# A change to a kernel

A Trainium2 kernel in raw Bass. Each change is traced through the code before it is run; then its result is given, and at the end why.

## The inputs

From the reference program:

~~~python
kernel_name = 'mk_xattn_ffn_d1_seqx_r4_925c16'
~~~

The reference program's inputs, by name, type and shape:

~~~text
x: float32 [32, 128, 1024]
ctx_1024: float32 [32, 128, 256]
L0_xattn_Wq: float32 [128, 128]
L0_xattn_Wk: float32 [128, 128]
L0_xattn_Wv: float32 [128, 128]
L0_xattn_Wskip: float32 [128, 128]
L0_ffn_qweight: int32 [512, 1024]
L0_ffn_scales: float32 [1024, 1]
L0_ffn_zeros: float32 [1024, 1]
L0_ffn_bias: float32 [1024]
~~~

## The kernel

This version passes the check below. Parts that the changes do not touch are left out, as marked.

~~~python
import numpy as np
import concourse.bass as bass
from concourse import mybir
from contextlib import ExitStack
F32 = mybir.dt.float32
F32R = mybir.dt.float32r
F16 = mybir.dt.float16
I32 = mybir.dt.int32
ALU = mybir.AluOpType
ACT = mybir.ActivationFunctionType
AX = mybir.AxisListType
def xattn_ffn_program(nc, x, ctx_in, wq, wk, wv, wskip, qweight, scales, zeros, bias, out):
    B, C, N = x.shape
    M = ctx_in.shape[2]
    OUT = qweight.shape[1]
    P = nc.NUM_PARTITIONS
    HALF = 512
    HALVES = N // HALF
    NT = N // P
    MT = M // P
    CHUNKS = 4
    TPC = NT // CHUNKS
    KT = N // P
    QT = qweight.shape[0] // P
    ZT = OUT // P
    EPS = 1e-5
    XN_SCALE = 1024.0
    P_SCALE = 2.0 ** 14
    V_TOP = 2.0 ** 15
    TINY = 1e-10
    SM_SCALE = 1.0 / float(np.sqrt(np.float32(C)))
    ZP_TERM, BIAS_IN, SEEDS = 8, 10, 11
    ROUND = float(2 ** 23)
    es = ExitStack()
    with es:
        def sb(name, shape, dt=F32):
            return es.enter_context(nc.sbuf_tensor("sb_" + name, shape, dt))
        def pb(name, shape, dt=F32):
            return es.enter_context(nc.psum_tensor("ps_" + name, shape, dt))
        def sem(name):
            return es.enter_context(nc.semaphore("s_" + name))
# ... lines 42 to 44 left out
        KEY, VAL, SKIP = range(3)
        proj = sb("proj", [C, 3, C])
        wsum, wmax, rw, w_inv = (sb(n, [C, 1]) for n in ("wsum", "wmax", "rw", "w_inv"))
        ident = sb("ident", [P, P])
# ... lines 49 to 51 left out
        nib_sb = sb("nib", [P, 2, OUT], I32)
        wf = sb("wf", [P, KT, OUT], F16)
        scale_row = sb("scale_row", [P, OUT])
        zp_sb = sb("zp", [P, 15, ZT])
        zp_small = sb("zp_small", [P, ZT], mybir.dt.uint32)
        seed_src = sb("seed_src", [P, ZT, 4, 32])
        seed_row = sb("seed_row", [P, OUT], F32R)
        seed_l = sb("seed_l", [P, 2, P], F32R)
        rs3 = sb("rs3", [P, 2, 2], F32R)
        x_sb = sb("x", [P, 4, N])
        ctx_sb = sb("ctx", [P, 2, M])
# ... lines 63 to 67 left out
        k_hi, k_lo = (sb(n, [P, 2, M], F32R) for n in ("k_hi", "k_lo"))
# ... lines 69 to 87 left out
        ps_o = [pb(f"o{k}", [P, HALF]) for k in range(HALVES)]
        ps_kv = pb("kv", [P, 2 * M])
        ps_y = [pb(f"y{k}", [P, HALF]) for k in range(HALVES)]
        ps_m = pb("m", [P, HALF])
        x_loaded, ctx_loaded, stored = sems("x_loaded", 4), sems("ctx_loaded", 2), sems("stored", 2)
        wkq_loaded, wvs_loaded = sem("wkq_loaded"), sem("wvs_loaded")
        q_loaded, row_loaded, zs_loaded = sems("q_loaded", QT), sem("row_loaded"), sem("zs_loaded")
        ident_made, ident_zero = sem("ident_made"), sem("ident_zero")
        w_step, w_scaled, proj_done, proj_kept = sem("w_step"), sem("w_scaled"), sem("proj_done"), sem("proj_kept")
        key_done, key_kept, k0_done, xchi0_done, xclo0_done = (sem(n) for n in ("key", "key_kept", "k0", "xchi0", "xclo0"))
        khi_done, klo_done = sem("khi"), sem("klo")
        nib_done, wf_done, zp_step = sem("nib_done"), sem("wf_done"), sem("zp_step")
        src_done, rows_turned, rows_done, seed_made = sem("src"), sem("rows_turned"), sem("rows"), sem("seed_made")
        st1_done, mv1_done, ve1_done, rstd1_done = (sem(n) for n in ("st1", "mv1", "ve1", "rstd1"))
        xc_done, xchi_done, xclo_done = (sem(n) for n in ("xc", "xchi", "xclo"))
        amax_done, kv_done, t_step, kvhi_done, kvlo_done = (sem(n) for n in ("amax", "kv", "t_step", "kvhi", "kvlo"))
        scores_done, max_done, exp_done = sems("scores", CHUNKS), sems("max", CHUNKS), sems("exp", CHUNKS)
# ... lines 105 to 112 left out
        def ran(b, back=0):
            return 0 <= b - back < B
        def nth(k, slots, per=16):
            return (k // slots + 1) * per
        def run_steps(step):
            for t in range(-2, B + 3):
                step(t)
        block = es.enter_context(nc.Block())
        @block.sync
        def _(sp):
# ... lines 123 to 179 left out
                    turn_probs(b, 1)
                if ran(a):
                    turn_xn(a)
            run_steps(step)
            for par in range(2):
                sp.wait_ge(stored[par], 32 * (B // 2))
        @block.gpsimd
        def _(pool):
# ... lines 188 to 192 left out
                               base=0, pattern=[[-1, P]], channel_multiplier=1).then_inc(ident_made, 1)
            pool.wait_ge(ident_made, 2)
            pool.memset(seed_l[:, :, :].bitcast(F32), 0.0).then_inc(seed_made, 1)
            pool.wait_ge(seed_made, 1)
            for k in (2, 3):
                pool.memset(seed_l[32 * k:32 * k + 1, :, :].bitcast(F32), 1.0).then_inc(seed_made, 1)
            pool.wait_ge(seed_made, 3)
            def write_out(c, h):
# ... lines 201 to 206 left out
            def normalise(b, j):
                pool.wait_ge(rsum_done[j], b + 1)
                for t in range(TPC):
                    last = pool.tensor_scalar(prob[:, j, t, :], prob[:, j, t, :], rsum[:, j, t:t + 1], P_SCALE,
                                              ALU.mult, ALU.mult)
                last.then_inc(norm_done[j], 1)
            def inverse_std1(m):
                pool.wait_ge(ve1_done, m + 1)
                if ran(m, 2):
                    pool.wait_ge(kvlo_done, m - 1)
                pool.tensor_tensor(rstd1[:, m % 2:m % 2 + 1], ve1[:, :], neg_half[:, :],
                                   ALU.pow).then_inc(rstd1_done, 1)
            def centred_lo(n, h):
                if h == 0:
                    pool.wait_ge(xchi_done, n)
                cols = slice(h * HALF, (h + 1) * HALF)
                last = pool.tensor_tensor(xc_lo[:, n % 3, cols], xc[:, cols], xc_hi[:, n % 3, cols].bitcast(F32),
                                          ALU.subtract)
                if h == HALVES - 1:
                    last.then_inc(xclo_done, 1)
            def inverse_std2(a):
                pool.wait_ge(ve2_done, a + 1)
                if ran(a, 1):
                    pool.wait_ge(xn_done, a)
                pool.tensor_tensor(rstd2[:, :], ve2[:, :], neg_half[:, :], ALU.pow).then_inc(rstd2_done, 1)
                pool.wait_ge(rstd2_done, a + 1)
                pool.tensor_scalar(nb2[:, :], mv2[:, 0:1], rstd2[:, :], -1.0, ALU.mult,
                                   ALU.mult).then_inc(nb2_done, 1)
            def split_row_sum(a):
                par = a % 2
                pool.wait_ge(xn_done, a + 1)
                if ran(a, 2):
                    pool.wait_ge(rs_loaded[par], nth(a - 2, 2, 48))
                pool.tensor_copy(rs3[:, par, 0:1], rs2[:, :]).then_inc(rshi_done, 1)
                pool.wait_ge(rshi_done, a + 1)
                pool.tensor_tensor(rs3[:, par, 1:2], rs2[:, :], rs3[:, par, 0:1].bitcast(F32),
                                   ALU.subtract).then_inc(rs3_done, 1)
            def xn_low(a):
                pool.wait_ge(xnhi_done, a + 1)
                for k in (0, KT // 2):
                    last = pool.tensor_tensor(xn_lo[:, k:k + KT // 2, :], xn[:, k:k + KT // 2, :],
                                              xn_hi[:, k:k + KT // 2, :], ALU.subtract)
                last.then_inc(xnlo_done, 1)
            def step(t):
                m, n, b, a, c = t + 2, t + 1, t, t - 1, t - 3
                if ran(c):
                    write_out(c, 0)
                    write_out(c, 1)
                if ran(b):
                    normalise(b, 0)
                if ran(m):
                    inverse_std1(m)
                if ran(n) and n > 0:
                    centred_lo(n, 0)
                if ran(b):
                    normalise(b, 1)
                    normalise(b, 2)
                if ran(n) and n > 0:
                    centred_lo(n, 1)
                if ran(a):
                    inverse_std2(a)
                if ran(b):
                    normalise(b, 3)
                if ran(a):
                    split_row_sum(a)
                    xn_low(a)
            run_steps(step)
        @block.scalar
        def _(act):
            for dst, src in ((wk_sb, wk), (wq_sb, wq)):
                act.dma_start(dst[:, :], src).then_inc(wkq_loaded, 16)
            for k, src in ((0, zeros), (1, scales), (BIAS_IN, bias)):
                act.dma_start(zp_sb[:, k, :], src.rearrange("a (p t) -> (a p) t", t=ZT)).then_inc(zs_loaded, 16)
            def keep_projections():
                act.wait_ge(proj_done, 2)
                for k in (VAL, SKIP):
                    act.activation(proj[:, k, :], ps_m[:, (k - VAL) * C:(k - VAL + 1) * C], ACT.Copy,
                                   scale=(1.0, -1.0)[k - VAL]).then_inc(proj_kept, 1)
            def centre(n):
                act.wait_ge(mv1_done, n + 1)
                if ran(n, 1):
                    act.wait_ge(xclo_done, n)
                act.activation(xc[:, :], x_sb[:, n % 4, :], ACT.Identity, bias=mv1[:, 0:1],
                               scale=-1.0).then_inc(xc_done, 1)
            def centred_hi(n):
                act.wait_ge(xc_done, n + 1)
                if ran(n, 3):
                    act.wait_ge(attn_done[1], n - 2)
                act.activation(xc_hi[:, n % 3, :], xc[:, :], ACT.Copy).then_inc(xchi_done, 1)
            def first_centred_hi(h):
                cols = slice(h * HALF, (h + 1) * HALF)
                act.wait_ge(xc_done, 1)
                act.activation(xc_hi[:, 0, cols], xc[:, cols], ACT.Copy).then_inc(xchi0_done, 1)
            def keys_hi(n):
# ... lines 301 to 303 left out
                    act.activation(k_hi[:, 0, :], ps_o[1][:, 0:M], ACT.Copy,
                                   scale=rstd1[:, 0:1]).then_inc(khi_done, 1)
                    return
                act.wait_ge(kv_done, n + 1)
                act.wait_ge(rstd1_done, n + 1)
                if ran(n, 2):
                    act.wait_ge(scores_done[3], n - 1)
                act.activation(k_hi[:, n % 2, :], ps_kv[:, 0:M], ACT.Copy,
                               scale=rstd1[:, n % 2:n % 2 + 1]).then_inc(khi_done, 1)
            def values_hi(n):
                act.wait_ge(t_step, 4 * (n + 1))
                act.wait_ge(kv_done, n + 1)
                if ran(n, 3):
                    act.wait_ge(attn_done[1], n - 2)
                act.activation(wsk_hi[:, n % 3, :], proj[:, SKIP, :], ACT.Copy, scale=sk_scale[:, :])
                act.activation(v_hi[:, n % 3, :], ps_kv[:, M:2 * M], ACT.Copy,
                               scale=v_scale[:, :]).then_inc(kvhi_done, 1)
            def exps(b, j):
                act.wait_ge(max_done[j], b + 1)
                if ran(b, 1):
                    act.wait_ge(plo_done[j // 2], b)
                for t in range(TPC):
                    done = act.activation(prob[:, j, t, :], ps_e[j % 2][:, t, :], ACT.Exp,
                                          bias=neg_max[:, j, t:t + 1], accum_out=esum[:, j, t:t + 1])
                done.then_inc(exp_done[j], 1)
            def probs_hi(b, h):
                act.wait_ge(norm_done[2 * h], b + 1)
                act.wait_ge(norm_done[2 * h + 1], b + 1)
                if ran(b, 1):
                    act.wait_ge(pt_loaded[h], 32 * b)
                act.activation(p_hi[:, h, :, :].rearrange("n k (t m) -> n k t m", m=P),
                               prob[:, 2 * h:2 * h + 2, :, :].rearrange("n j t (k m) -> n k (j t) m", m=P),
                               ACT.Copy).then_inc(phi_done[h], 1)
            def apply_norm2(a):
                act.wait_ge(nb2_done, a + 1)
                if ran(a, 1):
                    act.wait_ge(xnlo_done, a)
                    act.wait_ge(rs3_done, a)
                act.activation(xn[:, :, :].rearrange("c (t e) r -> c t e r", e=2),
                               x1[:, a % 3, :].rearrange("c (t r e) -> c t e r", e=2, r=P),
                               ACT.Identity, bias=nb2[:, :], scale=rstd2[:, :],
                               accum_out=rs2[:, :]).then_inc(xn_done, 1)
            def xn_high(a):
                act.wait_ge(xn_done, a + 1)
                if ran(a, 1):
                    act.wait_ge(xnt_loaded[(a - 1) % 2], nth(a - 1, 2, 32))
                act.activation(xn_hi[:, :, :], xn[:, :, :], ACT.Copy).then_inc(xnhi_done, 1)
            def unpack(k):
                act.wait_ge(nib_done, k + 1)
                act.activation(wf[:, 2 * k, :], nib_sb[:, k % 2, :], ACT.Copy, scale=1.0 / XN_SCALE)
                act.activation(wf[:, 2 * k + 1, :], q_sb[:, k, :], ACT.Copy,
                               scale=1.0 / XN_SCALE).then_inc(wf_done, 1)
            def step(t):
                n, b, a = t + 1, t, t - 1
                if n == 0:
                    centre(0)
                    first_centred_hi(0)
                    keys_hi(0)
                    first_centred_hi(1)
                    keep_projections()
                    values_hi(0)
                elif ran(n):
                    centre(n)
                if ran(b):
                    exps(b, 0)
                if t == 2:
                    unpack(3)
                if ran(n) and n > 0:
                    keys_hi(n)
                    values_hi(n)
                    centred_hi(n)
                if ran(b):
                    exps(b, 1)
                if t in (0, 1):
                    unpack(2 * t)
                if ran(b):
                    exps(b, 2)
                    probs_hi(b, 0)
                    exps(b, 3)
                if ran(a):
                    apply_norm2(a)
                if ran(b):
                    probs_hi(b, 1)
                if ran(a):
                    xn_high(a)
                if t == 0:
                    unpack(1)
            run_steps(step)
        @block.vector
        def _(dve):
            def scale_weights():
# ... lines 395 to 405 left out
            def stats1(m, h):
                if h == 0:
                    dve.wait_ge(x_loaded[m % 4], nth(m, 4))
                last = dve.bn_stats(st1[:, h, :], x_sb[:, m % 4, h * HALF:(h + 1) * HALF])
                if h == HALVES - 1:
                    last.then_inc(st1_done, 1)
            def aggregate1(m):
                dve.wait_ge(st1_done, m + 1)
                if ran(m, 1):
                    dve.wait_ge(xc_done, m)
                dve.bn_aggr(mv1[:, :], st1[:, :, :]).then_inc(mv1_done, 1)
            def variance1(m):
                dve.wait_ge(mv1_done, m + 1)
                if ran(m, 1):
                    dve.wait_ge(rstd1_done, m)
                dve.tensor_scalar(ve1[:, :], mv1[:, 1:2], EPS, 1.0, ALU.add, ALU.mult).then_inc(ve1_done, 1)
            def context_max(m):
                dve.wait_ge(ctx_loaded[m % 2], nth(m, 2))
                if ran(m, 2):
                    dve.wait_ge(kv_done, m - 1)
                dve.tensor_reduce(amax[:, m % 2:m % 2 + 1], ctx_sb[:, m % 2, :], AX.X, ALU.max,
                                  apply_absolute_value=True).then_inc(amax_done, 1)
# ... lines 428 to 439 left out
            def keep_key():
                dve.wait_ge(key_done, 1)
                dve.tensor_scalar(proj[:, KEY, :], ps_o[0][:, 0:C], -SM_SCALE, None, ALU.mult).then_inc(key_kept, 1)
            def first_centred_lo(h):
                cols = slice(h * HALF, (h + 1) * HALF)
                dve.wait_ge(xchi0_done, h + 1)
                done = dve.tensor_tensor(xc_lo[:, 0, cols], xc[:, cols], xc_hi[:, 0, cols].bitcast(F32), ALU.subtract)
                done.then_inc((xclo0_done, xclo_done)[h], 1)
            def keys_lo(n):
                src = ps_kv if n else ps_o[1]
                dve.wait_ge(khi_done, n + 1)
                dve.scalar_tensor_tensor(k_lo[:, n % 2, :], src[:, 0:M], rstd1[:, n % 2:n % 2 + 1],
                                         k_hi[:, n % 2, :].bitcast(F32), ALU.mult, ALU.subtract).then_inc(klo_done, 1)
            def values_lo(n):
                dve.wait_ge(kvhi_done, n + 1)
                dve.scalar_tensor_tensor(wsk_lo[:, n % 3, :], proj[:, SKIP, :], sk_scale[:, :],
                                         wsk_hi[:, n % 3, :].bitcast(F32), ALU.mult, ALU.subtract)
                dve.scalar_tensor_tensor(v_lo[:, n % 3, :], ps_kv[:, M:2 * M], v_scale[:, :],
                                         v_hi[:, n % 3, :], ALU.mult, ALU.subtract).then_inc(kvlo_done, 1)
            def row_max(b, j):
                dve.wait_ge(scores_done[j], b + 1)
                dve.tensor_reduce(neg_max[:, j, :], ps_e[j % 2][:, :, :], AX.X, ALU.max,
                                  negate=True).then_inc(max_done[j], 1)
            def invert(b, j):
                dve.wait_ge(exp_done[j], b + 1)
                dve.reciprocal(rsum[:, j, :], esum[:, j, :]).then_inc(rsum_done[j], 1)
            def probs_lo(b, h):
                dve.wait_ge(phi_done[h], b + 1)
                dve.tensor_tensor(p_lo[:, h, :, :].rearrange("n k (t m) -> n k t m", m=P),
                                  prob[:, 2 * h:2 * h + 2, :, :].rearrange("n j t (k m) -> n k (j t) m", m=P),
                                  p_hi[:, h, :, :].rearrange("n k (t m) -> n k t m", m=P),
                                  ALU.subtract).then_inc(plo_done[h], 1)
            def residual(a, h):
                cols = slice(h * HALF, (h + 1) * HALF)
                dve.wait_ge(attn_done[h], a + 1)
                if ran(a, 3) and h == 0:
                    dve.wait_ge(out_done[1], a - 2)
                dve.scalar_tensor_tensor(x1[:, a % 3, cols], ps_o[h][:, :], o_scale[:, a % 3:a % 3 + 1],
                                         x_sb[:, a % 4, cols], ALU.mult, ALU.add).then_inc(x1_done[h], 1)
            def stats2(a, h):
                dve.wait_ge(x1_done[h], a + 1)
                last = dve.bn_stats(st2[:, h, :], x1[:, a % 3, h * HALF:(h + 1) * HALF])
                if h == HALVES - 1:
                    last.then_inc(st2_done, 1)
# ... lines 484 to 491 left out
            def scale_product(q, h):
                dve.wait_ge(y_done[h], q + 1)
                if ran(q, 1):
                    dve.wait_ge(out_done[h], q)
                elif h == 0:
                    dve.wait_ge(row_loaded, 16)
                dve.tensor_tensor(prod[:, h, :], ps_y[h][:, :], scale_row[:, h * HALF:(h + 1) * HALF],
                                  ALU.mult).then_inc(prod_done[h], 1)
            def nibbles(k):
                dve.wait_ge(q_loaded[k], 16)
                if k >= 2:
                    dve.wait_ge(wf_done, k - 1)
                dve.tensor_scalar(nib_sb[:, k % 2, :], q_sb[:, k, :], 15, None, ALU.bitwise_and)
                dve.tensor_scalar(q_sb[:, k, :], q_sb[:, k, :], 4, 15, ALU.logical_shift_right,
                                  ALU.bitwise_and).then_inc(nib_done, 1)
            zp_count = [0]
            def link(ins):
                zp_count[0] += 1
                ins.then_inc(zp_step, 1)
                dve.wait_ge(zp_step, zp_count[0])
            def cut(hi, lo, v):
                link(dve.tensor_scalar(hi.bitcast(I32), v.bitcast(I32), -4096, None, ALU.bitwise_and))
                link(dve.tensor_tensor(lo, v, hi, ALU.subtract))
            z, s, recip, quot, qh, ql, sh, sl, rem, tmp = (zp_sb[:, k, :] for k in range(10))
            def zero_point_quotient():
                dve.wait_ge(zs_loaded, 48)
                link(dve.reciprocal(recip, s))
                link(dve.tensor_tensor(quot, z, recip, ALU.mult))
                cut(qh, ql, quot)
                cut(sh, sl, s)
                for n, (u, v) in enumerate(((qh, sh), (qh, sl), (ql, sh), (ql, sl))):
                    link(dve.tensor_tensor(tmp, u, v, ALU.mult))
                    link(dve.tensor_tensor(rem, z if n == 0 else rem, tmp, ALU.subtract))
                link(dve.tensor_tensor(tmp, rem, recip, ALU.mult))
                link(dve.tensor_tensor(quot, quot, tmp, ALU.add))
            def zero_point_factor():
                link(dve.scalar_tensor_tensor(qh, quot, -1.0, quot, ALU.mult, ALU.max))
                link(dve.tensor_scalar(zp_small[:, :], qh, ROUND, None, ALU.is_lt))
                link(dve.tensor_scalar(qh, qh, ROUND, ROUND, ALU.add, ALU.subtract))
                link(dve.tensor_scalar(ql, quot, 0.0, 2.0, ALU.is_ge, ALU.mult))
                link(dve.tensor_scalar(ql, ql, 1.0, None, ALU.subtract))
                link(dve.tensor_tensor(qh, qh, ql, ALU.mult))
                link(dve.copy_predicated(quot, zp_small[:, :], qh))
                link(dve.tensor_scalar(zp_sb[:, ZP_TERM, :], quot, -1.0 / XN_SCALE, None, ALU.mult))
            def seed_sources():
                zs, bs, zh, zl, bh, bl = (zp_sb[:, k, :] for k in (ZP_TERM, BIAS_IN, SEEDS, SEEDS + 1, SEEDS + 2,
                                                                   SEEDS + 3))
                cut(zh, zl, zs)
                link(dve.tensor_tensor(bs, bs, recip, ALU.mult))
                cut(bh, bl, bs)
                for k in range(4):
                    last = dve.tensor_copy(seed_src[:, :, k, :],
                                           zp_sb[:, SEEDS + k, :].unsqueeze(2).broadcast_to((P, ZT, 32)))
                last.then_inc(src_done, 1)
            def seed_rows():
                dve.wait_ge(rows_turned, 2)
                row = seed_row[:, :].rearrange("m (p t) -> m t p", t=ZT)
                for h in range(HALVES):
                    dve.tensor_copy(row[:, 4 * h:4 * h + 4, :],
                                    ps_y[h][:, :].rearrange("m (t p) -> m t p", p=P)).then_inc(rows_done, 1)
            def step(t):
                m, n, b, a, q, c = t + 2, t + 1, t, t - 1, t - 2, t - 3
                if ran(c):
                    scale_product(c, 1)
                if t == -2:
                    stats1(0, 0)
                    stats1(0, 1)
                    aggregate1(0)
                    variance1(0)
                    keep_key()
                    context_max(0)
                    scale_weights()
                    first_centred_lo(0)
                    keys_lo(0)
                    first_centred_lo(1)
                if t == -1:
                    stats1(1, 0)
                    stats1(1, 1)
                    aggregate1(1)
                    variance1(1)
                    context_max(1)
                    value_scale(0)
                    values_lo(0)
                if ran(b):
                    row_max(b, 0)
                if ran(n) and n > 0:
                    value_scale(n)
                if ran(m) and t >= 0:
                    stats1(m, 0)
                    stats1(m, 1)
                    aggregate1(m)
                if ran(b):
                    invert(b, 0)
                if ran(m) and t >= 0:
                    variance1(m)
                if ran(a):
                    residual(a, 0)
# ... lines 589 to 592 left out
                    stats2(a, 0)
                if ran(b):
                    invert(b, 1)
                if ran(n) and n > 0:
                    keys_lo(n)
                    values_lo(n)
                if t in (0, 1):
                    nibbles(2 * t)
                if t == 2:
                    seed_rows()
                if ran(b):
                    invert(b, 2)
                if ran(a):
# ... lines 606 to 611 left out
                if ran(b):
                    invert(b, 3)
                    probs_lo(b, 0)
                if ran(m) and t >= 0:
                    context_max(m)
                if t in (0, 1):
                    nibbles(2 * t + 1)
                if ran(q):
                    scale_product(q, 0)
                if ran(b):
                    probs_lo(b, 1)
                if t == 0:
                    zero_point_quotient()
                if t == 1:
                    zero_point_factor()
                    seed_sources()
            run_steps(step)
        @block.tensor
        def _(pe):
            HI_LO = ((0, 0), (0, 1), (1, 0))
# ... lines 632 to 642 left out
            def turn_seed_rows(h):
                pe.wait_ge(src_done, 1)
                for t in range(ZT // HALVES):
                    last = pe.transpose(ps_y[h][:, t * P:(t + 1) * P],
                                        seed_src[:, h * (ZT // HALVES) + t, :, :].rearrange("p k r -> p (k r)"),
                                        ident[:, :])
                last.then_inc(rows_turned, 1)
            def scores(b, j):
                if j >= 2:
                    pe.wait_ge(exp_done[j - 2], b + 1)
                elif ran(b, 1):
                    pe.wait_ge(exp_done[j + 2], b)
                for t in range(TPC):
                    cols = slice((j * TPC + t) * P, (j * TPC + t + 1) * P)
                    for i, (s, m) in enumerate(HI_LO):
                        last = pe.matmul(ps_e[j % 2][:, t, :], xc_p[s][:, b % 3, cols], k_p[m][:, b % 2, :],
                                         start=i == 0, stop=i == 2)
                last.then_inc(scores_done[j], 1)
            def keys_values(n):
                pe.wait_ge(ctx_loaded[n % 2], nth(n, 2))
                pe.wait_ge(amax_done, n + 1)
                if ran(n, 1):
                    pe.wait_ge(kvlo_done, n)
                pe.matmul(ps_m[:, HALF - 1:HALF], ones[:, :], amax[:, n % 2:n % 2 + 1], start=True, stop=True)
                if n > 0:
                    pe.matmul(ps_kv[:, 0:M], proj[:, KEY, :], ctx_sb[:, n % 2, :], start=True, stop=True)
                for t in range(MT):
                    last = pe.matmul(ps_kv[:, M + t * P:M + (t + 1) * P], ctx_sb[:, n % 2, t * P:(t + 1) * P],
                                     proj[:, VAL, :], start=True, stop=True)
                last.then_inc(kv_done, 1)
            def skip_attend(a, h):
                cols = slice(h * HALF, (h + 1) * HALF)
                if ran(a, 1):
                    pe.wait_ge(x1_done[h], a)
# ... lines 677 to 699 left out
                    pe.wait_ge(rs_loaded[par], nth(q, 2, 48))
                pe.matmul(ps_y[h][:, :], seed_l[:, par, :], seed_row[:, h * HALF:(h + 1) * HALF],
                          start=False, stop=True).then_inc(y_done[h], 1)
            def step(t):
                n, b, a, q = t + 1, t, t - 1, t - 2
                if ran(b):
                    pe.wait_ge(klo_done, b + 1)
                    if b == 0:
                        pe.wait_ge(xclo0_done, 1)
                    else:
                        pe.wait_ge(xclo_done, b + 1)
                    scores(b, 0)
                if t == -1:
                    pe.wait_ge(proj_kept, 2)
                if ran(n):
                    keys_values(n)
                if ran(a):
                    skip_attend(a, 0)
                if ran(b):
                    scores(b, 1)
                    if b == 0:
                        pe.wait_ge(xclo_done, 1)
                    scores(b, 2)
                if t == 2:
                    turn_seed_rows(0)
# ... lines 725 to 729 left out
                if ran(q):
                    ffn(q, 0)
                    ffn(q, 1)
            run_steps(step)
_INS = ["x", "ctx_1024", "L0_xattn_Wq", "L0_xattn_Wk", "L0_xattn_Wv", "L0_xattn_Wskip",
        "L0_ffn_qweight", "L0_ffn_scales", "L0_ffn_zeros", "L0_ffn_bias"]
def kernel(**inputs):
# ... lines 737 to 740 left out
    for name in _INS:
# ... lines 742 to 745 left out
        args.append(nc.dram_tensor(f"in_{name}_dram", a.shape, mybir.dt.from_np(a.dtype), kind="ExternalInput").ap())
    shape = inputs["x"].shape
    out = nc.dram_tensor("out_dram", shape, mybir.dt.float32, kind="ExternalOutput").ap()
# ... lines 749 to 752 left out
~~~

## The check

Each version is built for the chip and then run in the instruction-level simulator with its race detector on. The run must end, and the outputs must be finite and agree with the reference within bounds. A version can fail by a data race, a semaphore race, a deadlock, NaN or inf, wrong values, a read of memory that it has not written, or a refusal by the build. The simulator fills memory that was never written with NaN and refuses most reads of bytes that still belong to an earlier tile.

## Change 1, to the kernel above

~~~diff
--- before.py
+++ after.py
@@ -29,7 +29,7 @@
     V_TOP = 2.0 ** 15
     TINY = 1e-10
     SM_SCALE = 1.0 / float(np.sqrt(np.float32(C)))
-    ZP_TERM, BIAS_IN, SEEDS = 8, 10, 11
+    ZERO, SCALE, RECIP, QUOT, SPLIT, PRODS, REM, TMP, WORK, TERMS, SEEDS = 0, 1, 2, 3, 4, 8, 12, 13, 14, 16, 18
     ROUND = float(2 ** 23)
     es = ExitStack()
     with es:
@@ -52,9 +52,8 @@
         nib_sb = sb("nib", [P, 2, OUT], I32)
         wf = sb("wf", [P, KT, OUT], F16)
         scale_row = sb("scale_row", [P, OUT])
-        zp_sb = sb("zp", [P, 15, ZT])
-        zp_small = sb("zp_small", [P, ZT], mybir.dt.uint32)
-        seed_src = sb("seed_src", [P, ZT, 4, 32])
+        zp_sb = sb("zp", [P, 22, ZT])
+        bias_sb = sb("bias", [P, ZT])
         seed_row = sb("seed_row", [P, OUT], F32R)
         seed_l = sb("seed_l", [P, 2, P], F32R)
         rs3 = sb("rs3", [P, 2, 2], F32R)
@@ -95,6 +94,7 @@
         ident_made, ident_zero = sem("ident_made"), sem("ident_zero")
         w_step, w_scaled, proj_done, proj_kept = sem("w_step"), sem("w_scaled"), sem("proj_done"), sem("proj_kept")
         key_done, key_kept, k0_done, xchi0_done, xclo0_done = (sem(n) for n in ("key", "key_kept", "k0", "xchi0", "xclo0"))
+        k1_done, recip_done = sem("k1"), sem("recip")
         khi_done, klo_done = sem("khi"), sem("klo")
         nib_done, wf_done, zp_step = sem("nib_done"), sem("wf_done"), sem("zp_step")
         src_done, rows_turned, rows_done, seed_made = sem("src"), sem("rows_turned"), sem("rows"), sem("seed_made")
@@ -114,8 +114,8 @@
             return 0 <= b - back < B
         def nth(k, slots, per=16):
             return (k // slots + 1) * per
-        def run_steps(step):
-            for t in range(-2, B + 3):
+        def run_steps(step, first):
+            for t in range(first, B + 3):
                 step(t)
         block = es.enter_context(nc.Block())
         @block.sync
@@ -180,7 +180,7 @@
                     turn_probs(b, 1)
                 if ran(a):
                     turn_xn(a)
-            run_steps(step)
+            run_steps(step, -1)
             for par in range(2):
                 sp.wait_ge(stored[par], 32 * (B // 2))
         @block.gpsimd
@@ -247,6 +247,72 @@
                     last = pool.tensor_tensor(xn_lo[:, k:k + KT // 2, :], xn[:, k:k + KT // 2, :],
                                               xn_hi[:, k:k + KT // 2, :], ALU.subtract)
                 last.then_inc(xnlo_done, 1)
+            zp_count = [0]
+            def link(ins):
+                zp_count[0] += 1
+                ins.then_inc(zp_step, 1)
+                pool.wait_ge(zp_step, zp_count[0])
+            def zp(k, n=1):
+                return zp_sb[:, k:k + n, :]
+            def split(hi, lo, v, tmp):
+                link(pool.tensor_scalar(tmp, v, 4097.0, None, ALU.mult))
+                link(pool.tensor_tensor(hi, tmp, v, ALU.subtract))
+                link(pool.tensor_tensor(hi, tmp, hi, ALU.subtract))
+                link(pool.tensor_tensor(lo, v, hi, ALU.subtract))
+            def zero_point_quotient():
+                pool.wait_ge(zs_loaded, 48)
+                split(zp(SPLIT + 2), zp(SPLIT + 3), zp(SCALE), zp(TMP))
+                pool.wait_ge(recip_done, 1)
+                link(pool.tensor_tensor(zp(QUOT), zp(ZERO), zp(RECIP), ALU.mult))
+                split(zp(SPLIT), zp(SPLIT + 1), zp(QUOT), zp(TMP))
+                link(pool.tensor_tensor(zp(PRODS, 4).rearrange("p (u v) t -> p u v t", v=2),
+                                        zp(SPLIT, 2).unsqueeze(2).broadcast_to((P, 2, 2, ZT)),
+                                        zp(SPLIT + 2, 2).unsqueeze(1).broadcast_to((P, 2, 2, ZT)), ALU.mult))
+                for k in range(4):
+                    link(pool.tensor_tensor(zp(REM), zp(REM if k else ZERO), zp(PRODS + k), ALU.subtract))
+                link(pool.tensor_tensor(zp(TMP), zp(REM), zp(RECIP), ALU.mult))
+                link(pool.tensor_tensor(zp(QUOT), zp(QUOT), zp(TMP), ALU.add))
+            def zero_point_rounding():
+                size, sign, small = zp(WORK), zp(WORK + 1), zp(TMP)
+                link(pool.tensor_scalar(sign, zp(QUOT), 0.0, 2.0, ALU.is_ge, ALU.mult))
+                link(pool.tensor_scalar(sign, sign, 1.0, None, ALU.subtract))
+                link(pool.tensor_tensor(size, zp(QUOT), sign, ALU.mult))
+                link(pool.tensor_scalar(small, size, ROUND, None, ALU.is_lt))
+                link(pool.tensor_scalar(size, size, ROUND, None, ALU.add))
+                link(pool.tensor_scalar(size, size, ROUND, None, ALU.subtract))
+                link(pool.tensor_tensor(size, size, sign, ALU.mult))
+                link(pool.tensor_tensor(size, size, zp(QUOT), ALU.subtract))
+                link(pool.tensor_tensor(size, size, small, ALU.mult))
+                link(pool.tensor_tensor(zp(QUOT), zp(QUOT), size, ALU.add))
+            def seed_sources():
+                link(pool.tensor_scalar(zp(TERMS), zp(QUOT), -1.0 / XN_SCALE, None, ALU.mult))
+                link(pool.tensor_tensor(zp(TERMS + 1), bias_sb[:, :].unsqueeze(1), zp(RECIP), ALU.mult))
+                terms = zp_sb[:, SEEDS:SEEDS + 4, :].rearrange("p (v s) t -> p v s t", s=2)
+                split(terms[:, :, 0, :], terms[:, :, 1, :], zp(TERMS, 2), zp(WORK, 2))
+                pool.sem_inc(src_done, 1)
+            def run_in():
+                inverse_std1(0)
+                zero_point_quotient()
+                inverse_std1(1)
+                normalise(0, 0)
+                normalise(0, 1)
+                centred_lo(1, 0)
+                normalise(0, 2)
+                centred_lo(1, 1)
+                normalise(0, 3)
+                zero_point_rounding()
+                inverse_std1(2)
+                normalise(1, 0)
+                centred_lo(2, 0)
+                normalise(1, 1)
+                centred_lo(2, 1)
+                inverse_std1(3)
+                normalise(1, 2)
+                normalise(1, 3)
+                seed_sources()
+                inverse_std2(0)
+                split_row_sum(0)
+                xn_low(0)
             def step(t):
                 m, n, b, a, c = t + 2, t + 1, t, t - 1, t - 3
                 if ran(c):
@@ -256,12 +322,12 @@
                     normalise(b, 0)
                 if ran(m):
                     inverse_std1(m)
-                if ran(n) and n > 0:
+                if ran(n):
                     centred_lo(n, 0)
                 if ran(b):
                     normalise(b, 1)
                     normalise(b, 2)
-                if ran(n) and n > 0:
+                if ran(n):
                     centred_lo(n, 1)
                 if ran(a):
                     inverse_std2(a)
@@ -270,13 +336,14 @@
                 if ran(a):
                     split_row_sum(a)
                     xn_low(a)
-            run_steps(step)
+            run_in()
+            run_steps(step, 2)
         @block.scalar
         def _(act):
             for dst, src in ((wk_sb, wk), (wq_sb, wq)):
                 act.dma_start(dst[:, :], src).then_inc(wkq_loaded, 16)
-            for k, src in ((0, zeros), (1, scales), (BIAS_IN, bias)):
-                act.dma_start(zp_sb[:, k, :], src.rearrange("a (p t) -> (a p) t", t=ZT)).then_inc(zs_loaded, 16)
+            for dst, src in ((zp_sb[:, ZERO, :], zeros), (zp_sb[:, SCALE, :], scales), (bias_sb[:, :], bias)):
+                act.dma_start(dst, src.rearrange("a (p t) -> (a p) t", t=ZT)).then_inc(zs_loaded, 16)
             def keep_projections():
                 act.wait_ge(proj_done, 2)
                 for k in (VAL, SKIP):
@@ -304,7 +371,10 @@
                     act.activation(k_hi[:, 0, :], ps_o[1][:, 0:M], ACT.Copy,
                                    scale=rstd1[:, 0:1]).then_inc(khi_done, 1)
                     return
-                act.wait_ge(kv_done, n + 1)
+                if n == 1:
+                    act.wait_ge(k1_done, 1)
+                else:
+                    act.wait_ge(kv_done, n + 1)
                 act.wait_ge(rstd1_done, n + 1)
                 if ran(n, 2):
                     act.wait_ge(scores_done[3], n - 1)
@@ -353,42 +423,65 @@
                 act.activation(wf[:, 2 * k, :], nib_sb[:, k % 2, :], ACT.Copy, scale=1.0 / XN_SCALE)
                 act.activation(wf[:, 2 * k + 1, :], q_sb[:, k, :], ACT.Copy,
                                scale=1.0 / XN_SCALE).then_inc(wf_done, 1)
+            def run_in():
+                centre(0)
+                first_centred_hi(0)
+                keys_hi(0)
+                first_centred_hi(1)
+                keep_projections()
+                centre(1)
+                exps(0, 0)
+                exps(0, 1)
+                centred_hi(1)
+                exps(0, 2)
+                probs_hi(0, 0)
+                exps(0, 3)
+                keys_hi(1)
+                values_hi(0)
+                probs_hi(0, 1)
+                centre(2)
+                exps(1, 0)
+                centred_hi(2)
+                exps(1, 1)
+                values_hi(1)
+                unpack(0)
+                exps(1, 2)
+                probs_hi(1, 0)
+                exps(1, 3)
+                unpack(1)
+                keys_hi(2)
+                values_hi(2)
+                probs_hi(1, 1)
+                apply_norm2(0)
+                xn_high(0)
             def step(t):
                 n, b, a = t + 1, t, t - 1
-                if n == 0:
-                    centre(0)
-                    first_centred_hi(0)
-                    keys_hi(0)
-                    first_centred_hi(1)
-                    keep_projections()
-                    values_hi(0)
-                elif ran(n):
+                if ran(n):
                     centre(n)
                 if ran(b):
                     exps(b, 0)
-                if t == 2:
-                    unpack(3)
-                if ran(n) and n > 0:
+                if ran(n):
                     keys_hi(n)
                     values_hi(n)
                     centred_hi(n)
                 if ran(b):
                     exps(b, 1)
-                if t in (0, 1):
-                    unpack(2 * t)
+                if t == 2:
+                    unpack(2)
                 if ran(b):
                     exps(b, 2)
                     probs_hi(b, 0)
                     exps(b, 3)
+                if t == 2:
+                    unpack(3)
                 if ran(a):
                     apply_norm2(a)
                 if ran(b):
                     probs_hi(b, 1)
                 if ran(a):
                     xn_high(a)
-                if t == 0:
-                    unpack(1)
-            run_steps(step)
+            run_in()
+            run_steps(step, 2)
         @block.vector
         def _(dve):
             def scale_weights():
@@ -504,85 +597,93 @@
                 dve.tensor_scalar(nib_sb[:, k % 2, :], q_sb[:, k, :], 15, None, ALU.bitwise_and)
                 dve.tensor_scalar(q_sb[:, k, :], q_sb[:, k, :], 4, 15, ALU.logical_shift_right,
                                   ALU.bitwise_and).then_inc(nib_done, 1)
-            zp_count = [0]
-            def link(ins):
-                zp_count[0] += 1
-                ins.then_inc(zp_step, 1)
-                dve.wait_ge(zp_step, zp_count[0])
-            def cut(hi, lo, v):
-                link(dve.tensor_scalar(hi.bitcast(I32), v.bitcast(I32), -4096, None, ALU.bitwise_and))
-                link(dve.tensor_tensor(lo, v, hi, ALU.subtract))
-            z, s, recip, quot, qh, ql, sh, sl, rem, tmp = (zp_sb[:, k, :] for k in range(10))
-            def zero_point_quotient():
+            def scale_inverse():
                 dve.wait_ge(zs_loaded, 48)
-                link(dve.reciprocal(recip, s))
-                link(dve.tensor_tensor(quot, z, recip, ALU.mult))
-                cut(qh, ql, quot)
-                cut(sh, sl, s)
-                for n, (u, v) in enumerate(((qh, sh), (qh, sl), (ql, sh), (ql, sl))):
-                    link(dve.tensor_tensor(tmp, u, v, ALU.mult))
-                    link(dve.tensor_tensor(rem, z if n == 0 else rem, tmp, ALU.subtract))
-                link(dve.tensor_tensor(tmp, rem, recip, ALU.mult))
-                link(dve.tensor_tensor(quot, quot, tmp, ALU.add))
-            def zero_point_factor():
-                link(dve.scalar_tensor_tensor(qh, quot, -1.0, quot, ALU.mult, ALU.max))
-                link(dve.tensor_scalar(zp_small[:, :], qh, ROUND, None, ALU.is_lt))
-                link(dve.tensor_scalar(qh, qh, ROUND, ROUND, ALU.add, ALU.subtract))
-                link(dve.tensor_scalar(ql, quot, 0.0, 2.0, ALU.is_ge, ALU.mult))
-                link(dve.tensor_scalar(ql, ql, 1.0, None, ALU.subtract))
-                link(dve.tensor_tensor(qh, qh, ql, ALU.mult))
-                link(dve.copy_predicated(quot, zp_small[:, :], qh))
-                link(dve.tensor_scalar(zp_sb[:, ZP_TERM, :], quot, -1.0 / XN_SCALE, None, ALU.mult))
-            def seed_sources():
-                zs, bs, zh, zl, bh, bl = (zp_sb[:, k, :] for k in (ZP_TERM, BIAS_IN, SEEDS, SEEDS + 1, SEEDS + 2,
-                                                                   SEEDS + 3))
-                cut(zh, zl, zs)
-                link(dve.tensor_tensor(bs, bs, recip, ALU.mult))
-                cut(bh, bl, bs)
-                for k in range(4):
-                    last = dve.tensor_copy(seed_src[:, :, k, :],
-                                           zp_sb[:, SEEDS + k, :].unsqueeze(2).broadcast_to((P, ZT, 32)))
-                last.then_inc(src_done, 1)
+                dve.reciprocal(zp_sb[:, RECIP, :], zp_sb[:, SCALE, :]).then_inc(recip_done, 1)
             def seed_rows():
                 dve.wait_ge(rows_turned, 2)
                 row = seed_row[:, :].rearrange("m (p t) -> m t p", t=ZT)
                 for h in range(HALVES):
                     dve.tensor_copy(row[:, 4 * h:4 * h + 4, :],
                                     ps_y[h][:, :].rearrange("m (t p) -> m t p", p=P)).then_inc(rows_done, 1)
+            def run_in():
+                stats1(0, 0)
+                stats1(0, 1)
+                aggregate1(0)
+                variance1(0)
+                keep_key()
+                context_max(0)
+                scale_weights()
+                first_centred_lo(0)
+                keys_lo(0)
+                first_centred_lo(1)
+                stats1(1, 0)
+                stats1(1, 1)
+                aggregate1(1)
+                row_max(0, 0)
+                variance1(1)
+                context_max(1)
+                row_max(0, 1)
+                scale_inverse()
+                invert(0, 0)
+                value_scale(0)
+                invert(0, 1)
+                row_max(0, 2)
+                row_max(0, 3)
+                invert(0, 2)
+                stats1(2, 0)
+                probs_lo(0, 0)
+                invert(0, 3)
+                stats1(2, 1)
+                keys_lo(1)
+                aggregate1(2)
+                values_lo(0)
+                variance1(2)
+                row_max(1, 0)
+                probs_lo(0, 1)
+                row_max(1, 1)
+                invert(1, 0)
+                value_scale(1)
+                nibbles(0)
+                residual(0, 0)
+                invert(1, 1)
+                context_max(2)
+                values_lo(1)
+                row_max(1, 2)
+                row_max(1, 3)
+                stats2(0, 0)
+                nibbles(1)
+                invert(1, 2)
+                stats1(3, 0)
+                stats1(3, 1)
+                aggregate1(3)
+                variance1(3)
+                value_scale(2)
+                residual(0, 1)
+                probs_lo(1, 0)
+                invert(1, 3)
+                stats2(0, 1)
+                aggregate2(0)
+                keys_lo(2)
+                values_lo(2)
+                context_max(3)
+                nibbles(2)
+                probs_lo(1, 1)
             def step(t):
                 m, n, b, a, q, c = t + 2, t + 1, t, t - 1, t - 2, t - 3
                 if ran(c):
                     scale_product(c, 1)
-                if t == -2:
-                    stats1(0, 0)
-                    stats1(0, 1)
-                    aggregate1(0)
-                    variance1(0)
-                    keep_key()
-                    context_max(0)
-                    scale_weights()
-                    first_centred_lo(0)
-                    keys_lo(0)
-                    first_centred_lo(1)
-                if t == -1:
-                    stats1(1, 0)
-                    stats1(1, 1)
-                    aggregate1(1)
-                    variance1(1)
-                    context_max(1)
-                    value_scale(0)
-                    values_lo(0)
                 if ran(b):
                     row_max(b, 0)
-                if ran(n) and n > 0:
+                if ran(n):
                     value_scale(n)
-                if ran(m) and t >= 0:
+                if ran(m):
                     stats1(m, 0)
                     stats1(m, 1)
                     aggregate1(m)
                 if ran(b):
                     invert(b, 0)
-                if ran(m) and t >= 0:
+                if ran(m):
                     variance1(m)
                 if ran(a):
                     residual(a, 0)
@@ -593,12 +694,11 @@
                     stats2(a, 0)
                 if ran(b):
                     invert(b, 1)
-                if ran(n) and n > 0:
+                if ran(n):
                     keys_lo(n)
                     values_lo(n)
-                if t in (0, 1):
-                    nibbles(2 * t)
                 if t == 2:
+                    nibbles(3)
                     seed_rows()
                 if ran(b):
                     invert(b, 2)
@@ -612,20 +712,14 @@
                 if ran(b):
                     invert(b, 3)
                     probs_lo(b, 0)
-                if ran(m) and t >= 0:
+                if ran(m):
                     context_max(m)
-                if t in (0, 1):
-                    nibbles(2 * t + 1)
                 if ran(q):
                     scale_product(q, 0)
                 if ran(b):
                     probs_lo(b, 1)
-                if t == 0:
-                    zero_point_quotient()
-                if t == 1:
-                    zero_point_factor()
-                    seed_sources()
-            run_steps(step)
+            run_in()
+            run_steps(step, 2)
         @block.tensor
         def _(pe):
             HI_LO = ((0, 0), (0, 1), (1, 0))
@@ -643,9 +737,9 @@
             def turn_seed_rows(h):
                 pe.wait_ge(src_done, 1)
                 for t in range(ZT // HALVES):
-                    last = pe.transpose(ps_y[h][:, t * P:(t + 1) * P],
-                                        seed_src[:, h * (ZT // HALVES) + t, :, :].rearrange("p k r -> p (k r)"),
-                                        ident[:, :])
+                    last = pe.matmul(ps_y[h][:, t * P:(t + 1) * P],
+                                     zp_sb[:, SEEDS:SEEDS + 4, h * (ZT // HALVES) + t:h * (ZT // HALVES) + t + 1]
+                                     .broadcast_to((P, 4, 32)), ident[:, :], start=True, stop=True)
                 last.then_inc(rows_turned, 1)
             def scores(b, j):
                 if j >= 2:
@@ -664,12 +758,15 @@
                 if ran(n, 1):
                     pe.wait_ge(kvlo_done, n)
                 pe.matmul(ps_m[:, HALF - 1:HALF], ones[:, :], amax[:, n % 2:n % 2 + 1], start=True, stop=True)
-                if n > 0:
+                if n > 1:
                     pe.matmul(ps_kv[:, 0:M], proj[:, KEY, :], ctx_sb[:, n % 2, :], start=True, stop=True)
                 for t in range(MT):
                     last = pe.matmul(ps_kv[:, M + t * P:M + (t + 1) * P], ctx_sb[:, n % 2, t * P:(t + 1) * P],
                                      proj[:, VAL, :], start=True, stop=True)
                 last.then_inc(kv_done, 1)
+            def second_keys():
+                pe.wait_ge(ctx_loaded[1], 16)
+                pe.matmul(ps_kv[:, 0:M], proj[:, KEY, :], ctx_sb[:, 1, :], start=True, stop=True).then_inc(k1_done, 1)
             def skip_attend(a, h):
                 cols = slice(h * HALF, (h + 1) * HALF)
                 if ran(a, 1):
@@ -700,25 +797,40 @@
                     pe.wait_ge(rs_loaded[par], nth(q, 2, 48))
                 pe.matmul(ps_y[h][:, :], seed_l[:, par, :], seed_row[:, h * HALF:(h + 1) * HALF],
                           start=False, stop=True).then_inc(y_done[h], 1)
+            def keys_ready(b):
+                pe.wait_ge(klo_done, b + 1)
+                pe.wait_ge(xclo_done, b + 1)
+            def run_in():
+                pe.wait_ge(klo_done, 1)
+                pe.wait_ge(xclo0_done, 1)
+                scores(0, 0)
+                scores(0, 1)
+                pe.wait_ge(proj_kept, 2)
+                keys_values(0)
+                second_keys()
+                pe.wait_ge(xclo_done, 1)
+                scores(0, 2)
+                scores(0, 3)
+                keys_ready(1)
+                scores(1, 0)
+                scores(1, 1)
+                keys_values(1)
+                skip_attend(0, 0)
+                scores(1, 2)
+                scores(1, 3)
+                keys_values(2)
+                skip_attend(0, 1)
             def step(t):
                 n, b, a, q = t + 1, t, t - 1, t - 2
                 if ran(b):
-                    pe.wait_ge(klo_done, b + 1)
-                    if b == 0:
-                        pe.wait_ge(xclo0_done, 1)
-                    else:
-                        pe.wait_ge(xclo_done, b + 1)
+                    keys_ready(b)
                     scores(b, 0)
-                if t == -1:
-                    pe.wait_ge(proj_kept, 2)
                 if ran(n):
                     keys_values(n)
                 if ran(a):
                     skip_attend(a, 0)
                 if ran(b):
                     scores(b, 1)
-                    if b == 0:
-                        pe.wait_ge(xclo_done, 1)
                     scores(b, 2)
                 if t == 2:
                     turn_seed_rows(0)
@@ -730,7 +842,8 @@
                 if ran(q):
                     ffn(q, 0)
                     ffn(q, 1)
-            run_steps(step)
+            run_in()
+            run_steps(step, 2)
 _INS = ["x", "ctx_1024", "L0_xattn_Wq", "L0_xattn_Wk", "L0_xattn_Wv", "L0_xattn_Wskip",
         "L0_ffn_qweight", "L0_ffn_scales", "L0_ffn_zeros", "L0_ffn_bias"]
 def kernel(**inputs):
~~~

### Trace

1. The diff, hunk by hunk.
   - Constants: zp row names ZERO=0 to SEEDS=18.
   - Buffers: `zp_sb` goes to 22 rows, `bias_sb` is new, `zp_small` and `seed_src` go.
   - Semaphores: `k1_done` and `recip_done` are new.
   - `run_steps(step, first)`: SP starts at -1, the others at 2 after `run_in`.
   - Pool: the zero-point chain on `zp_step`, `seed_sources`, `run_in`.
   - ACT: DMA of bias to `bias_sb`, `keys_hi(1)` on `k1_done`, `run_in`, unpack placement.
   - DVE: `scale_inverse`, `run_in`, `nibbles(3)` at t=2.
   - PE: matmul in `turn_seed_rows`, `second_keys`, `keys_values` keys for n>1, `run_in`.

2. Zero-point rows. SPLIT covers 4..7, PRODS 8..11, REM 12, TMP 13, WORK 14..15, TERMS 16..17, SEEDS 18..21, so 22 rows hold all of them. ZERO, SCALE and `bias_sb` come from three DMAs, 16 each; Pool and DVE both wait for 48, the full sum. RECIP is written by DVE with `recip_done`, and Pool waits for it before `zp(ZERO)*zp(RECIP)`. Every Pool op is followed by its own `zp_step` wait, so in-place `hi = tmp - hi` reads finished data. No row is read before a write.

3. Are the numbers right? With 4097 = 2^12+1, `split` gives tmp-(tmp-v), a 12-bit high part, and an exact remainder. The products come out as qh·sh, qh·sl, ql·sh, ql·sl, subtracted in the old order. Rounding: |q|+2^23-2^23, times the sign, minus q, times `small`, plus q. The difference r-q is representable for |q|<2^23, so q+(r-q)=r; for larger q the mask gives 0. `terms` with (v s) puts zp high, zp low, bias high, bias low in rows 18..21, matching the old zh, zl, bh, bl. The arithmetic holds.

4. Operands. Pool touches only SBUF here. The product operand is P,2,2,ZT, three free dims. The seed matmul has stationary P,4,32 (128 columns, step 0 on the last) and moving `ident`, giving out[32k+r, p] = zp[p, SEEDS+k, t], as the transpose gave. Four start=True matmuls into one bank clear only the bits, and none of them accumulates. Sums are one term plus zeros. `pool.sem_inc(src_done,1)` follows the last `zp_step` wait, so it cannot fire early even as a sequencer instruction.

5. Does `second_keys` collide on `ps_kv`? `keys_values(0)` fills M:2M and raises `kv_done` to 1; the next matmul writes 0:M of the same tensor. The Trainium skill's PSUM page names a PE write beside a ScalarE read of one bank and quadrant as an error. The reader of M:2M is `values_hi(0)`, which waits only for `kv_done` 1 itself; however ACT issues `keys_hi(1)` before it, and that has `act.wait_ge(k1_done, 1)`. The ACT sequence therefore passes the second matmul's completion first. `values_lo(0)` waits for `kvhi_done` 1, later still. `value_scale` is left out; its source cannot be stated.

6. Next writes of `ps_kv`. `keys_values(1)` waits for `kvlo_done` 1. DVE issues `keys_lo(1)` (after `khi_done` 2) before `values_lo(0)`, and VectorE is strict FIFO, so both key readers precede that value. It writes only M:2M because n>1 is false. `keys_values(2)` waits for `kvlo_done` 2 and rewrites both halves; `keys_hi(2)` waits for `kv_done` 3. `keys_lo(1)` and `values_hi(0)` may read the bank together. The PSUM page counts reads too, which leaves a hardware worry; no bytes are written in that window, so it is no memory race.

7. Batch 0 deadlock walk. ACT: centre(0), first highs, keys_hi(0), projections, centre(1) on `xclo_done` 1, from DVE's first_centred_lo(1). DVE reaches aggregate1(1) on `xc_done` 1, row_max(0,0), variance1(1) on `rstd1_done` 1, row_max(0,1), scale_inverse. Pool blocks on `recip_done` after inverse_std1(0); nothing DVE needs before scale_inverse comes from later Pool work. Then invert(0,0), exps(0,1), scores(0,2) on `exp_done[0]`, row_max(0,2), row_max(0,3), invert(0,2). probs_lo(0,0) needs normalise(0,0) and (0,1), whose inverses are done. centred_lo(1,0) needs `xchi_done` 1, issued by ACT before exps(0,2). It advances.

8. Batch 1 walk. PE `keys_ready(1)` needs `klo_done` 2 and `xclo_done` 2; both follow keys_lo(1) and centred_lo(1,1). centre(2) needs mv1 3 and xclo 2. values_hi(1) needs value_scale(1), after PE keys_values(1). unpack(0) needs nibbles(0), which precedes residual(0,0). Pool stops at inverse_std1(3) for ve1 4 and kvlo 2; DVE's variance1(3) follows invert(1,2), and exps(1,2) needs `plo_done[1]` 1 and row_max(1,2), with no later Pool result. probs_hi(1,0) needs normalise(1,0) and (1,1), before that stop. keys_lo(2) needs unpack(1) passed, i.e. `nib_done` 2, already issued. nibbles(2) needs `wf_done` 1. normalise(1,3) needs invert(1,3), before probs_lo(1,1). The chain is acyclic. skip_attend's further waits are left out.

9. Handover at t=2. Pool continues with m=4, n=3, b=2, a=1; `run_in` covered inverse_std1 0..3, centred_lo 1..2 and stage a=0. ACT covered n to 2; DVE m to 3 and n to 2; PE n to 2 and attend 0. unpack(2) has nib 3; unpack(3) waits for nibbles(3), on `wf_done` 2 from unpack(1). PE's ffn follows in step 2, and DVE's scale_product(0,0) follows nibbles(3), seed_rows and invert(2,3), so exps(2,3) and unpack(3) do not depend on it. A middle step t and the last are the old body, the removed guards being true for t≥2.

10. Slot reuse in the moved order. neg_max[0] rewritten by row_max(1,0): scores(1,0) waited for `exp_done[2]` 1. rsum[0] by invert(1,0): exps(1,0) follows probs_hi(0,0), which waited for the norms. rstd1 slot 0 by inverse_std1(2): `kvlo_done` 1. k_hi slot 0 by keys_hi(2): `scores_done[3]` 1. v_scale: value_scale(1) comes after PE keys_values(1), which waited for `kvlo_done` 1. xc by centre(2): `xclo_done` 2. The two incrementers of `xclo_done` are ordered, since Pool waits for `xchi_done` 1, which follows ACT's wait for 1.

11. SP skipping t=-2: its step body is left out, so whether that trip issued anything is not decided here.

12. Weighing. No printed line yields a fault. The riskiest new access is `second_keys` into the bank that holds batch 0's values, closed by `act.wait_ge(k1_done, 1)` standing before `values_hi(0)`. Remaining doubts are builder acceptance of the broadcast stationary and `sem_inc`, and SP's hidden first trip. The forecast is that it will pass.

Verdict before the run: it passes the check (chance of passing: 76 in 100).

### Result

The version was refused by the build.

~~~text
AssertionError: matmul: the stationary operand (lhsT) lowers to [[176, 128], [8, 4], [0, 32]], which must be a [K, M] pattern with exactly one free dimension (got 3 dims including the partition dim); slice or rearrange lhsT so its free dims merge (the compiler back end: "RHS AP can only have one free dimension")
  line 846, in _: run_steps(step, 2)
  line 119, in run_steps: step(t)
  line 836, in step: turn_seed_rows(0)
  line 740, in turn_seed_rows: last = pe.matmul(ps_y[h][:, t * P:(t + 1) * P],
~~~

## Trying a fix

Step 4 passed the seed matmul, and step 12 left acceptance of its broadcast stationary as a doubt. In `[[176, 128], [8, 4], [0, 32]]`, 176 is 22 rows of 8, [8, 4] the rows, [0, 32] the repeat. These cannot merge; stored copies in a restored `seed_src`, filled by Pool, give one free dimension.

~~~diff
--- before.py
+++ after.py
@@ -55,4 +55,5 @@
         zp_sb = sb("zp", [P, 22, ZT])
         bias_sb = sb("bias", [P, ZT])
+        seed_src = sb("seed_src", [P, ZT, 4, 32])
         seed_row = sb("seed_row", [P, OUT], F32R)
         seed_l = sb("seed_l", [P, 2, P], F32R)
@@ -290,5 +291,8 @@
                 terms = zp_sb[:, SEEDS:SEEDS + 4, :].rearrange("p (v s) t -> p v s t", s=2)
                 split(terms[:, :, 0, :], terms[:, :, 1, :], zp(TERMS, 2), zp(WORK, 2))
-                pool.sem_inc(src_done, 1)
+                for k in range(4):
+                    last = pool.tensor_copy(seed_src[:, :, k, :],
+                                            zp_sb[:, SEEDS + k, :].unsqueeze(2).broadcast_to((P, ZT, 32)))
+                last.then_inc(src_done, 1)
             def run_in():
                 inverse_std1(0)
@@ -739,6 +743,6 @@
                 for t in range(ZT // HALVES):
                     last = pe.matmul(ps_y[h][:, t * P:(t + 1) * P],
-                                     zp_sb[:, SEEDS:SEEDS + 4, h * (ZT // HALVES) + t:h * (ZT // HALVES) + t + 1]
-                                     .broadcast_to((P, 4, 32)), ident[:, :], start=True, stop=True)
+                                     seed_src[:, h * (ZT // HALVES) + t, :, :].rearrange("p k r -> p (k r)"),
+                                     ident[:, :], start=True, stop=True)
                 last.then_inc(rows_turned, 1)
             def scores(b, j):
~~~

The stationary operand becomes 128 adjacent elements, so its two free dimensions merge. The last Pool copy raises `src_done`, in the manner `normalise` already uses. Against the original kernel SBUF grows by only 224 bytes per partition, which should fit. The larger risk is a fault hidden by the refusal: the new `run_in` orders, or the `ps_kv` handover, have not yet been simulated. These read as sound, so passing is likelier. Chance of passing: 77 in 100.

The patched version failed with a data race.

~~~text
PsumBankConflict: PSUM bank conflict (core 0): DVE READ(ps_kv) and the earlier Activation READ(ps_kv) both use PSUM bank 4, partitions 0-31, and nothing orders them: the earlier instruction is Activation instruction #25 and engine DVE is only synchronized with Activation instructions through #23. Two engines may not access one 2048-byte PSUM bank within the same 32-partition quadrant at the same time, reads included and whether or not their bytes overlap (here partitions 0-127 on Activation and 0-127 on DVE): the bank is one single-ported RAM per partition and the hardware does not arbitrate. On trn2 the NEFF runs to completion and NRT reports TRAINIUM_NC_ERROR_TYPE_PSUM_COLLISION (NRT_EXEC_COMPLETED_WITH_ERR, code 1004), a colliding read can return corrupted data and a colliding Activation or DVE write is mostly dropped; measured for every pairing of a PE write, an Activation read or write and a DVE read or write in one block, clean across quadrants and across banks. Order the two with a semaphore wait, or put them on different banks. (neuron-cc's scheduler fences such pairs, in a p
~~~

### A second try, on top of the first

The operand refusal is gone, and a fault it hid now shows. DVE and Activation both read `ps_kv` in bank 4, unordered: DVE knows Activation only through #23, while the read is #25. ACT's `run_in` issues `keys_hi(1)`, then in `values_hi(0)` first `wsk_hi` and next the `v_hi` read. DVE's `keys_lo(1)` waits only for `khi_done` 2. Step 6 saw this pair but called it no race. In the main loop `invert(b, 1)` waits for an exp issued after `values_hi(n)`; the new `run_in` lost that order. `keys_lo(2)` has the same gap: its last inverse follows `exps(1, 3)`, issued before `values_hi(2)`. A repair must put each key read behind that values read: `kvhi_done` 1 and 3.

~~~diff
--- before.py
+++ after.py
@@ -640,4 +640,5 @@
                 invert(0, 3)
                 stats1(2, 1)
+                dve.wait_ge(kvhi_done, 1)
                 keys_lo(1)
                 aggregate1(2)
@@ -669,4 +670,5 @@
                 stats2(0, 1)
                 aggregate2(0)
+                dve.wait_ge(kvhi_done, 3)
                 keys_lo(2)
                 values_lo(2)
~~~

Each wait covers the ACT read that could overlap. Neither should close a cycle: `value_scale(0)` and `value_scale(2)` are issued earlier on DVE, and `values_hi(0)` and `values_hi(2)` need no later DVE result. Later batches keep the order through `invert(b, 1)`. The remaining risk is another conflict further on, perhaps in `ps_m` or through left-out lines of `value_scale` and SP. The printed handovers read as ordered, so passing is likelier than not. Chance of passing: 77 in 100.

The patched version passed the check.

The pass confirms that both faults are gone and that the waits close no cycle; the patched version was not run on a chip. The patch cures them. The wait before `keys_lo(2)` was not tested alone. "Must" is too strong: a wait for `klo_done` 2 in `values_hi(0)` and for 3 in `values_hi(2)` could order the reads the other way; that was not run. Given up are the removal of `seed_src`, 4096 bytes a partition, and the unordered start of these key reads.

## Why change 1 failed

The rule that decides the build, exactly one free dimension for a matmul's stationary operand, comes from the message. Before the change `"p k r -> p (k r)"` on `seed_src` gave steps 32 and 1, and since 32 × 1 = 32 they merged.

The second fault has its own rule, in the conflict message and on the Trainium skill's PSUM page: two engines may not use one bank and quadrant at the same time, two reads included. Before the change `keys_lo(0)` read `ps_o[1]`, and each later `keys_lo(n)` came after an `invert` that already ordered it.

On a chip. The build refuses this version, so no program exists and nothing reaches a chip.

The trace in hindsight. Step 4 went wrong. It described "stationary P,4,32 (128 columns, step 0 on the last)", checked only the values, and assumed that 128 elements in any pattern are legal. The removed rearrange to `(k r)` was the clue. Step 12 named "builder acceptance of the broadcast stationary" as a doubt but left it unworked, and its "No printed line yields a fault" was wrong twice.

Step 5 said that `values_hi(0)` "waits only for `kv_done` 1 itself"; it also has `act.wait_ge(t_step, 4 * (n + 1))`, which does not change that step's conclusion.

Step 6 found the second fault and set it aside. It rightly saw that the two reads may meet, and the first try's run refused just that, because the check counts bank collisions as well as bytes. It did not name `keys_lo(2)` and `values_hi(2)`, which the printed order left open in the same way. The patched version orders both pairs; no run showed the second pair failing.

To carry over. When a change feeds a matmul's stationary operand from a strided or broadcast view, write out its step and count pairs and check that the free dimensions merge into one: for nonzero steps, outer step equal to inner count times inner step. When it reorders engines' work, also find what orders every two accesses by different engines to one PSUM bank in the same 32-partition quadrant, reads included.
